# A change to a kernel

A Trainium2 kernel in raw Bass. Each change is traced through the code before it is run; then its result is given, and at the end why.

## The inputs

From the reference program:

~~~python
kernel_name = 'mk_conv_seq_d2_conv_nhwc512_r2_5fb94e'
~~~

The reference program's inputs, by name, type and shape:

~~~text
x: float32 [4, 32, 32, 256]
L0_conv_ln_g: float32 [256]
L0_conv_ln_b: float32 [256]
L0_conv_wq: float32 [256, 256]
L0_conv_bq: float32 [256]
L0_conv_wv: float32 [256, 256]
L0_conv_bv: float32 [256]
L0_conv_dw_w: float32 [256, 1, 7, 7]
L0_conv_dw_b: float32 [256]
L0_conv_pw_w: float32 [2, 256, 1, 1]
L0_conv_mq_w: float32 [256, 256]
L0_conv_mq_b: float32 [256]
L0_conv_mk_w: float32 [256, 256]
L0_conv_mk_b: float32 [256]
L0_conv_mv_w: float32 [256, 256]
L0_conv_mv_b: float32 [256]
L0_conv_mo_w: float32 [256, 256]
L0_conv_mo_b: float32 [256]
L0_conv_mlp_w: float32 [256, 256]
L0_conv_mlp_b: float32 [256]
L1_conv_w_theta: float32 [256, 32]
L1_conv_b_theta: float32 [32]
L1_conv_w_phi: float32 [256, 32]
L1_conv_b_phi: float32 [32]
L1_conv_w_g: float32 [256, 128]
L1_conv_b_g: float32 [128]
L1_conv_w_o: float32 [128, 256]
L1_conv_b_o: float32 [256]
L1_conv_sigma: float32 []
~~~

## The kernel

This version passes the check below. Parts that the changes do not touch are left out, as marked.

~~~python
from contextlib import ExitStack
import numpy as np
import concourse.bass as bass
from concourse import mybir
F32 = mybir.dt.float32
F32R = mybir.dt.float32r
I32 = mybir.dt.int32
ALU = mybir.AluOpType
ACT = mybir.ActivationFunctionType
AX = mybir.AxisListType
P = 128
B, H, W, C = 4, 32, 32, 256
HW = H * W
NT = HW // P
# ... lines 15 to 22 left out
NJ = HW // C
# ... lines 24 to 26 left out
UNITS = NHG * NJ
# ... lines 28 to 75 left out
FRONT_SLOTS = {"qimg0": 0, "qimg1": 1, "conv0": 2, "qh0": 4, "conv1": 3, "off": 4, "kh": 6, "qh1": 7}
FRONT_SLOTS_OF_1 = {"conv0": 1, "conv1": 2, "off": 3, "qh0": 4, "kh": 6, "qh1": 7}
FIRST_STEPS, LAST_STEPS = range(6), range(6, TAPS * TAPS)
def in_front(b, s, stage):
    slots_of = FRONT_SLOTS_OF_1 if b == 0 else FRONT_SLOTS
    return b + 1 < B and slots_of.get(stage) == s
def dense_order():
    order = [("qimg", 0, cb, jp) for cb in range(CB) for jp in range(2)]
    order += [("qh", 0, 0, hg) for hg in range(NHG)] + [("conv", 0, cb) for cb in range(CB)]
    order += [("qh", 0, 1, 0), ("off", 0), ("qh", 0, 1, 1)] + [("qimg", 1, 0, jp) for jp in range(2)]
    order += [("kh", 0)] + [("qimg", 1, 1, jp) for jp in range(2)]
    for b, s in slots():
# ... lines 88 to 93 left out
        if in_front(b, s, "off"):
            order += [("off", n)]
        if s == 0:
            order += [("den", mm)] * fin + [("o", mm, cb, jp) for cb in range(2) for jp in range(2)] * fin
            order += [("qimg", n, 0, jp) for jp in range(2)] * in_front(b, s, "qimg0")
# ... lines 99 to 107 left out
        if in_front(b, s, "conv0"):
            order += [("conv", n, 0)]
        if in_front(b, s, "conv1") and s == 2:
# ... lines 111 to 113 left out
        if in_front(b, s, "qh1"):
# ... lines 115 to 117 left out
        if in_front(b, s, "conv1") and s == 3:
            order += [("conv", n, 1)]
        if in_front(b, s, "qimg1"):
# ... lines 121 to 125 left out
        if in_front(b, s, "qh0"):
# ... lines 127 to 131 left out
        if in_front(b, s, "kh"):
# ... lines 133 to 163 left out
def build(nc, a, out):
# ... lines 165 to 168 left out
    with ctx:
# ... lines 170 to 204 left out
        xa = sb("xa", [P, NT, C])
        xln = sb("xln", [P, NT, C])
# ... lines 207 to 221 left out
        st1 = sb("st1", [P, NT, 6])
        mv1 = sb("mv1", [P, NT, 2])
        rs1 = sb("rs1", [P, NT])
# ... lines 225 to 232 left out
        z_all = sb("z_all", [P, 2, 2, NJ, C])
        z = [z_all[:, k] for k in range(2)]
        zn = sb("zn", [P, NJ, C])
        st2 = st1
        mv2 = sb("mv2", [P, NT, 2])
        rs2 = sb("rs2", [P, NT])
# ... lines 239 to 245 left out
        rd1 = sb("rd1", [P, NT])
# ... lines 247 to 287 left out
        ln1_stat = signal("ln1_stat", NT)
        ln1_aggr = signal("ln1_aggr", NT)
        ln1_log = signal("ln1_log", 1)
        ln1_dev = signal("ln1_dev", 1)
        ln1_scaled = signal("ln1_scaled", NT)
        xln_ready = signal("xln_ready", NT)
# ... lines 294 to 309 left out
        ln2_stat = signal("ln2_stat", NT)
        ln2_aggr = signal("ln2_aggr", NT)
        ln2_log = signal("ln2_log", 2)
        ln2_dev = signal("ln2_dev", 2)
        zn_done = signal("zn_done", NT)
# ... lines 315 to 380 left out
        def norm_tile(b, cb):
            return xa[:, 0:NJ] if b == B - 1 and cb else zn[:]
# ... lines 383 to 390 left out
        def by_rows_of(ps):
            return ps.rearrange("p a s -> p (a s)").rearrange("p (q j) -> p j q", j=NJ)
# ... lines 393 to 397 left out
        def _(sp):
            def load_a(b):
                if b:
                    sp.wait_ge(xln_ready.sem, xln_ready.at(b - 1, NT))
                rows = x_rows[b].rearrange("(t p) c -> p t c", p=P)
                for half in range(2):
                    sp.dma_start(xa[:, half * NJ:(half + 1) * NJ], rows[:, half * NJ:(half + 1) * NJ]
                                 ).then_inc(xa_in[half].sem, 16)
            def load_z(b):
# ... lines 407 to 414 left out
                sp.dma_start(z[b % 2], x_rows[b].rearrange("(k p j) c -> p k j c", k=2, j=NJ)).then_inc(z_in.sem, 16)
# ... lines 416 to 449 left out
            def store(b):
                rows = out_rows[b].rearrange("(k p j) c -> p k j c", k=2, j=NJ)
# ... lines 452 to 456 left out
            def slot(b, s):
                n, mm = b + 1, b - 2
                cur, front, fin = b < B, n < B, 0 <= mm < B
                if in_front(b, s, "qimg1"):
# ... lines 461 to 471 left out
                if in_front(b, s, "conv0") and b:
# ... lines 473 to 475 left out
                if in_front(b, s, "kh"):
# ... lines 477 to 497 left out
        def _(pe):
# ... lines 499 to 546 left out
            def q_image(b, cb):
                for jp in range(2):
                    ps = open_bank(dense, "qimg", b, cb, jp)
                    if cb == 0:
                        pe.wait_ge(xln_ready.sem, xln_ready.at(b, (jp + 1) * NJ))
# ... lines 552 to 570 left out
            def offsets(b):
                ps = open_bank(dense, "off", b)
                pe.wait_ge(conv_done.sem, conv_done.at(b, 1))
                read_by(dense, "conv", b, 1)
                for st in range(2):
                    for kt in range(CB):
                        ins = pe.matmul(ps[:, 0, 2 * st:2 * st + 2], gel[:, kt, st * P:(st + 1) * P], pw_c[:, kt:4:2],
                                        start=kt == 0, stop=kt == 1)
                close_bank(ins, dense, "off", b)
            def queries(b, half, groups=range(NHG)):
                for hg in groups:
                    ps = open_bank(dense, "qh", b, half, hg)
                    for kt in range(2):
                        ins = pe.matmul(ps[:].rearrange("p a s -> p (a s)"), w_qh[:, kt, hg * P:(hg + 1) * P],
                                        xln_tile(b)[:, kt:NT:2, half * P:(half + 1) * P], start=kt == 0, stop=kt == 1)
# ... lines 586 to 655 left out
            def turn_rows(b, cb):
                for kt in range(CB):
                    ps = open_bank(dense, "znt", b, cb, kt)
                    if kt == 0:
                        pe.wait_ge(zn_done.sem, zn_done.at(b, (cb + 1) * NJ))
                    for j in range(NJ):
# ... lines 662 to 666 left out
                    ps = open_bank(dense, "mlp", b, cb, jp)
                    if jp == 0:
                        read_by(dense, "znt", b, cb, 0)
                        read_by(dense, "znt", b, cb, 1)
                    for jj in range(2):
                        j = 2 * jp + jj
                        for kt in range(CB):
                            pe.matmul(ps[:, jj, :], turned_tile(b)[:, kt, cb * HALF + j * P:cb * HALF + (j + 1) * P],
                                      mlp[:, kt, :], start=kt == 0, stop=False)
                        ins = pe.matmul(ps[:, jj, :], ones_r[:], mlpb_hl[:], start=False, stop=True)
                    close_bank(ins, dense, "mlp", b, cb, jp)
            def turn_output(b, cb):
                for kt in range(CB):
                    ps = open_bank(dense, "yt", b, cb, kt)
                    if kt == 0:
                        pe.wait_ge(y_done.sem, y_done.at(b, 2 * cb + 2))
                    for j in range(NJ):
                        ins = pe.transpose(ps[:, j // 2, (j % 2) * P:(j % 2 + 1) * P],
                                           z[b % 2][:, cb, j, kt * P:(kt + 1) * P], ident)
                    close_bank(ins, dense, "yt", b, cb, kt)
            def project1(b, name, w, lh):
                ps = open_bank(dense, name, b, lh)
                for kt in range(CB):
                    read_by(dense, "yt", b, lh, kt)
                    ins = pe.matmul(ps[:].rearrange("p a s -> p (a s)"), w[:, kt, :],
                                    turned_tile(b)[:, kt, lh * HALF:(lh + 1) * HALF], start=kt == 0, stop=kt == 1)
                close_bank(ins, dense, name, b, lh)
            def scores1(b, lh):
                if lh == 0:
                    pe.wait_ge(ph_step.sem, ph_step.at(b, 4))
                    pe.wait_ge(th_lo.sem, th_lo.at(b, 2))
                open_bank(s_ring, "s1", b, lh)
                for n in range(4):
                    ins = pe.matmul(ps_s[:, n, :], th_st[0:96, n * S_ + lh * P:n * S_ + (lh + 1) * P],
                                    ph_st[0:96, :], start=True, stop=True)
                close_bank(ins, s_ring, "s1", b, lh)
            def max_rows1(b):
                ps = open_bank(dense, "mxt1", b)
                for lh in range(2):
                    read_by(s_ring, "s1", b, lh)
                    ins = pe.transpose(ps[0:4, 0, lh * P:(lh + 1) * P], mx1[:, lh, :], ident)
                close_bank(ins, dense, "mxt1", b)
            def shifted1(b, lh):
                if lh == 0:
                    pe.wait_ge(max1_in.sem, max1_in.at(b, 2))
                open_bank(t_ring, "t1", b, lh)
                for mt in range(2):
                    ins = pe.matmul(ps_t[:, 2 * mt:2 * mt + 2, :].rearrange("p a s -> p (a s)"),
                                    ph_st[0:98, mt * P:(mt + 1) * P], th_st[0:98, lh * HALF:(lh + 1) * HALF],
                                    start=True, stop=True)
                close_bank(ins, t_ring, "t1", b, lh)
            def project_g(b):
                ps = open_bank(dense, "gwo", b)
                pe.wait_ge(g_bias.sem, g_bias.at(b, 1))
                for mt in range(2):
                    ins = pe.matmul(ps[:, mt, :], g_pool[:, mt * P:(mt + 1) * P], w_o[:], start=True, stop=True)
                close_bank(ins, dense, "gwo", b)
            def sums1(b):
                ps = open_bank(dense, "den", b)
                for lh in range(2):
                    read_by(t_ring, "t1", b, lh)
                for mt in range(2):
                    for q in range(4):
                        rows = turned_tile(b)[:, mt].rearrange("p (cb j q r) -> p q cb j r", cb=2, q=4, j=NJ)[:, q]
                        ins = pe.matmul(ps[32 * q:32 * q + 32, 0, :], ones[:], rows, start=mt == 0, stop=mt == 1)
                close_bank(ins, dense, "den", b)
            def mix1(b, cb):
                for jp in range(2):
                    ps = open_bank(dense, "o", b, cb, jp)
                    if cb == 0 and jp == 0:
                        read_by(dense, "gwo", b)
                    for jj in range(2):
                        j = 2 * jp + jj
                        for mt in range(2):
                            ins = pe.matmul(ps[:, jj, :],
                                            turned_tile(b)[:, mt, cb * HALF + j * P:cb * HALF + (j + 1) * P],
                                            gwo[:, mt, :], start=mt == 0, stop=mt == 1)
                    close_bank(ins, dense, "o", b, cb, jp)
            def slot(b, s):
                n, m, mm = b + 1, b - 1, b - 2
# ... lines 747 to 752 stand in the diff
                    scores(b, s, 0)
                if unit_of(b, s, 2):
# ... lines 755 to 761 stand in the diff
                    mix1(mm, 0)
                    mix1(mm, 1)
                if s == 0 and cur:
                    scores(b, s, 0)
                if s == 0 and b == 0:
                    value_rows(b)
                if in_front(b, s, "qimg0"):
                    q_image(n, 0)
                if s == 0 and post:
                    turn_rows(m, 0)
                if s == 1 and post:
                    mlp_rows(m, 0)
                if s == 2 and cur and b:
                    value_rows(b)
                if s == 3 and post:
                    project(m, 1, 0)
                    project(m, 1, 1)
                    project1(m, "tp", w_tp, 0)
                if s == 4 and post:
                    turn_rows(m, 1)
                if in_front(b, s, "conv0"):
                    conv(n, 0, FIRST_STEPS if b == 0 else range(TAPS * TAPS))
                if in_front(b, s, "conv1") and b == 0:
                    conv(n, 1, FIRST_STEPS)
                if s == 6 and post:
                    project1(m, "tp", w_tp, 1)
                    project1(m, "g", w_g, 1)
                if s == 7 and post:
                    max_rows1(m)
                    project_g(m)
                if cur:
                    scores(b, s, 1)
                if unit_of(b, s, 2):
                    shifted(*unit_of(b, s, 2), 1)
                if in_front(b, s, "conv0") and b == 0:
                    conv(n, 0, LAST_STEPS)
                if in_front(b, s, "conv1"):
                    conv(n, 1, LAST_STEPS if b == 0 else range(TAPS * TAPS))
                if in_front(b, s, "qimg1"):
                    q_image(n, 1)
                if s == 2 and post:
                    turn_output(m, 0)
                if s == 3 and post:
                    project1(m, "g", w_g, 0)
                if in_front(b, s, "qh0"):
                    queries(n, 0)
                if s == 4 and post:
                    mlp_rows(m, 1)
                if s == 5 and post:
                    turn_output(m, 1)
                if s == 6 and post:
                    scores1(m, 0)
                if in_front(b, s, "kh"):
                    keys(n)
                if s == 6 and post:
                    scores1(m, 1)
                if s == 7:
                    if b == 0:
                        for_rest.wait(pe)
                    for lh in range(2):
                        project(b, 0, lh)
                        if post:
                            shifted1(m, lh)
            for_q.wait(pe)
            turn_weights(wq, ps_s[:, 0:2, :])
            setup_queries()
            q_image(0, 0)
            setup_vectors()
            q_image(0, 1)
            setup_bias()
            pe.wait_ge(setup_act, A_QUERY)
            queries(0, 0)
            pe.wait_ge(setup_pool, P_CONV)
            conv(0, 0)
            pe.wait_ge(setup_pool, P_CONV + 1)
            conv(0, 1)
            queries(0, 1, [0])
            offsets(0)
            queries(0, 1, [1])
            setup_values()
# ... lines 842 to 891 left out
        def _(act):
# ... lines 893 to 901 left out
            def row_deviation(b):
                with_exp()
                act.wait_ge(ln1_aggr.sem, ln1_aggr.at(b, NT))
# ... lines 905 to 907 left out
            def residual_deviation(b, cb):
                with_exp()
                rows = slice(cb * NJ, (cb + 1) * NJ)
                act.wait_ge(ln2_aggr.sem, ln2_aggr.at(b, (cb + 1) * NJ))
# ... lines 912 to 924 left out
            def offset_tanh(b):
                with_gelu()
                ps = await_bank(act, dense, "off", b)
                drain(act.activation(pos[:], ps[:, 0, 0:4], ACT.Tanh), dense, "off", b)
# ... lines 929 to 977 left out
            def output_turned(b, cb):
                for kt in range(CB):
                    ps = await_bank(act, dense, "yt", b, cb, kt)
                    drain(act.activation(
                        turned_tile(b)[:, kt, cb * HALF:(cb + 1) * HALF].rearrange("p (q j) -> p q j", j=NJ),
                        ps[:].rearrange("p a (c q) -> p q (a c)", c=2), ACT.Copy), dense, "yt", b, cb, kt)
            def theta_hi(b, lh):
                ps = await_bank(act, dense, "tp", b, lh)
                act.activation(th_st[0:3 * C8, lh * HALF:(lh + 1) * HALF].rearrange("p (j q) -> p j q", j=NJ),
# ... lines 987 to 997 left out
            def slot(b, s):
# ... lines 999 to 1002 left out
                if in_front(b, s, "off"):
                    offset_tanh(n)
                if in_front(b, s, "qh1"):
# ... lines 1006 to 1029 left out
                if in_front(b, s, "qh0"):
                    query_hi(n, 0)
                if in_front(b, s, "conv1"):
# ... lines 1033 to 1038 left out
                if in_front(b, s, "kh"):
# ... lines 1040 to 1110 left out
        def _(dve):
# ... lines 1112 to 1143 left out
            def row_stats(b, tiles=range(NT)):
                for t in tiles:
                    if t % NJ == 0:
                        dve.wait_ge(xa_in[t // NJ].sem, xa_in[t // NJ].at(b, 1))
                    dve.bn_stats(st1[:, t, :], xa[:, t, :]).then_inc(ln1_stat.sem, 1)
                if NT - 1 not in tiles:
                    return
                dve.wait_ge(ln1_stat.sem, ln1_stat.at(b, NT))
                for t in range(NT):
                    dve.bn_aggr(mv1[:, t, :], st1[:, t, :]).then_inc(ln1_aggr.sem, 1)
            def row_scale(b, tiles):
                if 0 in tiles:
                    dve.wait_ge(ln1_aggr.sem, ln1_aggr.at(b, NT))
# ... lines 1157 to 1159 left out
            def row_shift(b, tiles):
                dve.wait_ge(ln1_dev.sem, ln1_dev.at(b, 1))
                if b >= 2 and 0 in tiles:
                    for hg in range(NHG):
                        await_bank(dve, dense, "qh", 0 if b == 2 else b - 1, 1, hg)
                for t in tiles:
                    dve.wait_ge(ln1_scaled.sem, ln1_scaled.at(b, t + 1))
                    dve.scalar_tensor_tensor(xln_tile(b)[:, t, :], xa[:, t, :], rs1[:, t:t + 1], lnb_all[:],
                                             ALU.mult, ALU.add).then_inc(xln_ready.sem, 1)
            def row_norm(b, tiles):
                row_scale(b, tiles)
                row_shift(b, tiles)
# ... lines 1172 to 1197 left out
            def positions(b):
                k = dense.use("off", b)
                dve.wait_ge(k.drained, k.done)
                dve.scalar_tensor_tensor(pos[:], pos[:], POS_SCALE, refs, ALU.mult, ALU.add).then_inc(pos_step.sem, 1)
                dve.wait_ge(pos_step.sem, pos_step.at(b, 1))
                dve.tensor_scalar(base[:], pos[:], -0.5, 0.0, ALU.add, ALU.max).then_inc(pos_step.sem, 1)
                dve.wait_ge(pos_step.sem, pos_step.at(b, 2))
                dve.tensor_scalar(base[:], base[:], float(W - 2), ROUND, ALU.min, ALU.add).then_inc(pos_step.sem, 1)
                dve.wait_ge(pos_step.sem, pos_step.at(b, 3))
                dve.tensor_scalar(base[:], base[:], ROUND, None, ALU.subtract).then_inc(pos_step.sem, 1)
                dve.wait_ge(pos_step.sem, pos_step.at(b, 4))
                dve.scalar_tensor_tensor(rows[:], base[:, 0:4:2], float(W), base[:, 1:4:2], ALU.mult,
                                         ALU.add).then_inc(pos_step.sem, 1)
                dve.wait_ge(pos_step.sem, pos_step.at(b, 5))
                for below in range(2):
                    dve.tensor_scalar(row_of[:, below, :], rows[:], float(b * HW + below * W), float(C), ALU.add,
                                      ALU.mult).then_inc(row_done.sem, 1)
# ... lines 1215 to 1272 left out
            def residual(b, cb):
# ... lines 1274 to 1284 left out
                first, last = cb * NJ, (cb + 1) * NJ
# ... lines 1286 to 1288 left out
            def residual_norm(b, cb):
# ... lines 1290 to 1293 left out
                    dve.wait_ge(y_done.sem, y_done.at(b - 1, 4))
                for j in range(NJ):
                    n = cb * NJ + j
                    dve.tensor_scalar(norm_tile(b, cb)[:, j, :], z[b % 2][:, cb, j, :], mv2[:, n, 0:1], rs2[:, n:n + 1],
                                      ALU.subtract, ALU.mult).then_inc(zn_done.sem, 1)
            def outputs(b, cb):
                for jp in range(2):
                    k = dense.use("mlp", b, cb, jp)
                    part = z[b % 2][:, cb, 2 * jp:2 * jp + 2, :]
                    dve.wait_ge(k.drained, k.done)
                    dve.tensor_tensor(part, part, norm_tile(b, cb)[:, 2 * jp:2 * jp + 2, :], ALU.add).then_inc(y_done.sem, 1)
            def pooled(src, dst):
                return dve.tensor_reduce(
                    dst.rearrange("p (y x) -> p y x", x=W // 2),
                    src.rearrange("p a s -> p (a s)").rearrange("p (y i x k) -> p y x i k", i=2, k=2, x=W // 2),
                    AX.XY, ALU.max)
            def theta_phi(b, lh):
                ps = await_bank(dve, dense, "tp", b, lh)
                dve.wait_ge(th_hi.sem, th_hi.at(b, lh + 1))
                mid_rows, n = slice(C8, 2 * C8), slice(lh * HALF, (lh + 1) * HALF)
                part = th_st[mid_rows, n].rearrange("p (j q) -> p j q", j=NJ)
                dve.scalar_tensor_tensor(part, by_rows_of(ps[mid_rows]), bth_c[mid_rows], part.bitcast(F32), ALU.add,
                                         ALU.subtract).then_inc(th_lo.sem, 1)
                drain(pooled(ps[3 * C8:4 * C8], ph_pool[:, lh * P:(lh + 1) * P]), dense, "tp", b, lh)
            def g_rows(b, lh):
                ps = await_bank(dve, dense, "g", b, lh)
                drain(pooled(ps[:], g_pool[:, lh * P:(lh + 1) * P]), dense, "g", b, lh)
            def phi_parts(b):
                for lh in range(2):
                    k = dense.use("tp", b, lh)
                    dve.wait_ge(k.drained, k.done)
                bias = bph_c[2 * C8:3 * C8]
                for row in range(3):
                    dve.tensor_scalar(ph_st[row * C8:(row + 1) * C8], ph_pool, bias, None,
                                      ALU.add).then_inc(ph_step.sem, 1)
                dve.wait_ge(ph_step.sem, ph_step.at(b, 3))
                lo = ph_st[2 * C8:3 * C8]
                dve.scalar_tensor_tensor(lo, ph_pool, bias, lo.bitcast(F32), ALU.add,
                                         ALU.subtract).then_inc(ph_step.sem, 1)
            def g_biased(b):
                for lh in range(2):
                    k = dense.use("g", b, lh)
                    dve.wait_ge(k.drained, k.done)
                dve.tensor_scalar(g_pool[:], g_pool[:], bg_c, None, ALU.add).then_inc(g_bias.sem, 1)
            def maxima1(b, lh):
                await_bank(dve, s_ring, "s1", b, lh)
                drain(dve.tensor_reduce(mx1[:, lh, :], ps_s[:], AX.X, ALU.max), s_ring, "s1", b, lh)
            def maxima1_lo(b):
                ps = await_bank(dve, dense, "mxt1", b)
                dve.wait_ge(max1_hi.sem, max1_hi.at(b, 1))
                drain(dve.tensor_tensor(mx1_t[:, 1, :], ps[0:4, 0, :], mx1_t[:, 0, :].bitcast(F32), ALU.subtract),
                      dense, "mxt1", b)
            def g_projected(b):
                ps = await_bank(dve, dense, "gwo", b)
                drain(dve.tensor_tensor(gwo[:], ps[:], over_rows(bo_all, 2), ALU.add), dense, "gwo", b)
            def result_rows(b, cb):
                for jp in range(2):
                    ps = await_bank(dve, dense, "o", b, cb, jp)
                    for jj in range(2):
                        j = 2 * jp + jj
                        n = cb * NJ + j
                        part = z[b % 2][:, cb, j, :]
                        ins = dve.scalar_tensor_tensor(part, ps[:, jj, :], rd1[:, n:n + 1], part, ALU.mult, ALU.add)
                    drain(ins, dense, "o", b, cb, jp)
            def result(b):
                ps = await_bank(dve, dense, "den", b)
                drain(dve.transpose(rden1, ps[:, 0, :]), dense, "den", b)
                k = dense.use("den", b)
                dve.wait_ge(k.drained, k.done)
                dve.reciprocal(rd1[:], rden1[:, 0:S_:32]).then_inc(rd1_step.sem, 1)
                dve.wait_ge(rd1_step.sem, rd1_step.at(b, 1))
                dve.tensor_scalar(rd1[:], rd1[:], sigma[:], None, ALU.mult).then_inc(rd1_step.sem, 1)
                dve.wait_ge(rd1_step.sem, rd1_step.at(b, 2))
                result_rows(b, 0)
            def slot(b, s):
                n, m, mm = b + 1, b - 1, b - 2
                cur, front, post, fin = b < B, n < B, 0 <= m < B, 0 <= mm < B
                if unit_of(b, s, 1):
                    maxima_lo(*unit_of(b, s, 1))
                if in_front(b, s, "qh1"):
# ... lines 1374 to 1382 stand in the diff
                if s == 0 and fin:
                    result(mm)
                    result_rows(mm, 1)
                if s == 0 and cur:
                    maxima(b, s, 0)
# ... lines 1388 to 1394 stand in the diff
                if in_front(b, s, "conv0"):
                    conv_out(n, 0)
                if s == 3 and post:
                    residual(m, 1)
                    theta_phi(m, 0)
                if s == 6 and post:
                    theta_phi(m, 1)
                    phi_parts(m)
                if s == 7 and post:
                    maxima1_lo(m)
                if s == 7 and post:
                    g_projected(m)
                if cur:
                    maxima(b, s, 1)
                if s == 6 and post:
                    maxima1(m, 0)
                if s == 3 and post:
                    g_rows(m, 0)
                if in_front(b, s, "qh0"):
                    query_lo(n, 0)
                if s == 3 and post:
                    residual_norm(m, 1)
                if in_front(b, s, "off"):
                    corner_weights(n)
                if s == 4 and b and n + 1 < B:
                    row_stats(n + 1)
                if s in (3, 4) and b == 0:
                    row_stats(n + 1, range(NJ) if s == 3 else range(NJ, NT))
                if s == 5 and n + 1 < B:
                    row_scale(n + 1, range(NT) if b else range(NJ))
                if s == 6 and post:
                    g_rows(m, 1)
                    g_biased(m)
                if in_front(b, s, "kh"):
                    key_lo(n)
                if s == 6 and b == 0:
                    row_scale(n + 1, range(NJ, NT))
                if s == 6 and post:
                    maxima1(m, 1)
                if s == 7 and cur:
                    if b == 0:
# ... lines 1436 to 1442 stand in the diff
                normalise(m, UNITS - 3)
                result(m - 1)
                normalise(m, UNITS - 2)
                result_rows(m - 1, 1)
                normalise(m, UNITS - 1)
                residual(m, 1)
                outputs(m, 0)
                residual_norm(m, 1)
                theta_phi(m, 0)
                g_rows(m, 0)
                outputs(m, 1)
                theta_phi(m, 1)
                phi_parts(m)
                maxima1(m, 0)
                g_rows(m, 1)
                g_biased(m)
                maxima1(m, 1)
                maxima1_lo(m)
                g_projected(m)
                result(m)
                result_rows(m, 1)
            row_stats(0)
            for_norm.wait(dve)
            row_norm(0, range(NJ))
            row_norm(0, range(NJ, NT))
            setup_orders()
            for_image.wait(dve)
            dve.wait_ge(setup_pool, P_QPAD1)
            q_image(0, 0)
            setup_columns()
            q_image(0, 1)
            setup_bias()
            bias_row_parts()
            dve.wait_ge(setup_dve, D_BIAS)
            query_lo(0, 0)
            conv_out(0, 0)
            row_stats(1)
            row_scale(1, range(NT))
            for_q.wait(dve)
            positions(0)
            corner_weights(0)
            row_shift(1, range(NT))
            query_lo(0, 1)
            sampled(0)
            q_image(1, 0)
            setup_values()
            key_lo(0)
            q_image(1, 1)
            for b, s in slots():
                slot(b, s)
            tail(B - 1)
        @block.gpsimd
        def _(pool):
            def bias_rows(b):
                pool.wait_ge(z_in.sem, z_in.at(b, 1))
                for half in range(2):
                    for jp in range(2):
                        part = z[b % 2][:, half, 2 * jp:2 * jp + 2, :]
                        pool.tensor_tensor(part, part, over_rows(mob_all, 2), ALU.add).then_inc(z_biased.sem, 1)
            def max_row(b, u):
                hg, c0 = unit_at(u)
                for part in range(2):
                    if part == 0:
                        pool.wait_ge(max_hi.sem, max_hi.at(b, u + 1))
                    else:
                        k = dense.use("mxt", b, u)
                        pool.wait_ge(k.drained, k.done)
                    pool.dma_start(q_st[96 + part:97 + part, hg * HQ:(hg + 1) * HQ, c0:c0 + S_].bitcast(F32),
                                   mx_t[32 * part:32 * part + HQ, u % 2, :].bitcast(F32)).then_inc(max_in[u % 2].sem, 16)
            def outputs(b, cb):
                for jp in range(2):
                    k = dense.use("mlp", b, cb, jp)
                    part = z[b % 2][:, cb, 2 * jp:2 * jp + 2, :]
                    pool.wait_ge(k.drained, k.done)
                    pool.tensor_tensor(part, part, norm_tile(b, cb)[:, 2 * jp:2 * jp + 2, :], ALU.add).then_inc(y_done.sem, 1)
            def sampled(b):
                pool.wait_ge(ramp_step.sem, ramp_step.at(b, 6))
                for st in range(2):
                    pool.wait_ge(corners_in[st].sem, corners_in[st].at(b, 2))
                    if st == 0:
# ... lines 1523 to 1556 left out
            def slot(b, s):
# ... lines 1558 to 1560 left out
                if in_front(b, s, "off"):
# ... lines 1562 to 1585 left out
            pool.wait_ge(xln_ready.sem, xln_ready.at(0, NT))
# ... lines 1587 to 1624 left out
~~~

## The check

Each version is built for the chip and then run in the instruction-level simulator with its race detector on. The run must end, and the outputs must be finite and agree with the reference within bounds. A version can fail by a data race, a semaphore race, a deadlock, NaN or inf, wrong values, a read of memory that it has not written, or a refusal by the build. The simulator fills memory that was never written with NaN and refuses most reads of bytes that still belong to an earlier tile.

## Change 1, to the kernel above

~~~diff
--- before.py
+++ after.py
@@ -747,6 +747,8 @@
                 cur, post, fin = b < B, 0 <= m < B, 0 <= mm < B
                 if unit_of(b, s, 1):
                     max_rows(*unit_of(b, s, 1))
+                if in_front(b, s, "off") and b:
+                    offsets(n)
                 if in_front(b, s, "qh1"):
                     queries(n, 1)
                 if s and cur:
@@ -755,7 +757,7 @@
                     shifted(*unit_of(b, s, 2), 0)
                 if unit_of(b, s, 3):
                     values(*unit_of(b, s, 3))
-                if in_front(b, s, "off"):
+                if in_front(b, s, "off") and b == 0:
                     offsets(n)
                 if s == 0 and fin:
                     sums1(mm)
@@ -1374,9 +1376,11 @@
                     query_lo(n, 1)
                 if s and cur:
                     maxima(b, s, 0)
+                if in_front(b, s, "off") and b:
+                    positions(n)
                 if s == 2 and in_front(b, 1, "qimg1"):
                     q_image(n, 1)
-                if in_front(b, s, "off"):
+                if in_front(b, s, "off") and b == 0:
                     positions(n)
                 if unit_of(b, s, 3):
                     normalise(*unit_of(b, s, 3))
@@ -1388,7 +1392,8 @@
                 if s == 0 and post:
                     residual_norm(m, 0)
                 if in_front(b, s, "qimg0"):
-                    row_shift(n, range(NJ, NT))
+                    if b >= 2:
+                        row_shift(n, range(NJ, NT))
                     q_image(n, 0)
                 if s == (2 if b else 0) and cur:
                     value_rows(b)
@@ -1436,7 +1441,7 @@
                         for_rest.wait(dve)
                     residual(b, 0)
                 if s == 7 and n + 1 < B:
-                    row_shift(n + 1, range(NJ))
+                    row_shift(n + 1, range(NJ) if b else range(NT))
             def tail(m):
                 maxima_lo(m, UNITS - 1)
                 residual_norm(m, 0)
~~~

### Trace

**Step 1. The hunks in order.**
- PE `slot`: `offsets(n)` for b >= 1 moves ahead of `queries(n, 1)`, scores, shifted and values. It touches a dense PSUM bank, `gel`, `pw_c`, and `conv_done`.
- PE `slot`: the old place keeps `offsets(n)` for b == 0 only.
- DVE `slot`: `positions(n)` for b >= 1 moves ahead of the `q_image` of s == 2. It touches `pos`, `base`, `rows`, `row_of` and `pos_step`.
- DVE `slot`, qimg0 place: `row_shift(n, range(NJ, NT))` runs only for b >= 2. It touches `xa`, `rs1`, `xln_tile` and `xln_ready`.
- DVE `slot`, s == 7: `row_shift(n + 1, ...)` takes all 8 tiles when b == 0, else 4.
- `dense_order` is not changed.

**Step 2. How often and where offsets runs.**
`in_front(b, s, "off")` uses `FRONT_SLOTS_OF_1` for b == 0, so slot 3, and `FRONT_SLOTS` otherwise, so slot 4. It also needs b + 1 < 4. Thus offsets(1) runs at (0, 3) in the old place, offsets(2) at (1, 4) and offsets(3) at (2, 4) in the new place. At b = 3 none runs. The two guards `and b` and `and b == 0` are complementary, so each image gets exactly one call and one `close_bank`.

**Step 3. Does the dense ring still open in its listed order?**
`dense_order` places `("off", n)` after lines 88 to 93, which are left out, and before the s == 0 entries. In PE slot 4 the new order is max_rows (dense "mxt"), offsets, scores, shifted, values. Slot 4 has no qh1, since both tables put that in slot 7. Scores and shifted in the visible sibling functions use `s_ring` and `t_ring`, not dense.

The open question is `values`: would it take a dense bank listed before off? Its body is left out. The printed qh1 lines bear on this. PE opens `queries(n, 1)` before `values(...)` in slot 7, while the qh1 test in `dense_order` stands at line 114, well after line 93. If lines 88 to 93 listed a values bank, slot 7 would already open qh before values against a list saying the reverse. So the printed lines point to values not sharing that list, and off still follows mxt. The hidden lines leave some residual doubt.

**Step 4. Can the earlier offsets deadlock PE?**
It waits `conv_done.at(b, 1)` and `read_by(dense, "conv", b, 1)`. For b >= 1 `FRONT_SLOTS` gives conv1 slot 3, so PE issued all of `conv(n, 1, range(TAPS * TAPS))` in the previous slot. ACT handles conv1 in its slot 3 (the `in_front(b, s, "conv1")` branch), which precedes its slot 4 `offset_tanh`. DVE's conv branch is conv0, in slot 2.

For a cycle, something ahead of ACT's slot 3 conv work would have to need a PE slot 4 product issued after offsets. The visible ACT inputs for slot 3 come from PE slot 3 or earlier, among them the tp bank of `project1(m, "tp", w_tp, 0)` and shifted of slot 3. The mxt transposes of slot 4 still come before offsets. The bank that off reuses needs the drain of its earlier dense use, `conv(n, 1)` of slot 3, which ACT handles in its slot 3. That needs PE's slot 3 conv, already issued. No cycle appears; some ACT lines are unseen.

**Step 5. Data around off.**
`gel` is read after `conv_done` and `read_by(dense, "conv", b, 1)`, so its new content is complete; the move does not weaken these waits. Its next overwrite is a whole image later. `pos` is written by `offset_tanh`, whose place in ACT order is unchanged. For image 2 at (1, 4), the previous readers on DVE ran at (0, 3) in `positions(1)` and `corner_weights(1)`. Score maxima of many later units lie between, and ACT's work depends on them. The bank drain semaphore then gates `positions` through `k.drained`.

**Step 6. The positions move.**
For b >= 1 it runs at s == 4. The only block it jumps is guarded by `s == 2`. At s == 4 the DVE instruction stream is therefore the same as before: maxima(b, 4, 0), positions, normalise. For b == 0 it stays put. Nothing changes in `pos_step` counts.

**Step 7. Coverage of row_shift.**
Image 1 is shifted whole in the preamble. Image 2: at (0, 7), n + 1 = 2, tiles 0 to 7. At (1, 0) qimg0 is in front with n = 2, and b >= 2 is false, so nothing repeats. Image 3: at (1, 7), tiles 0 to 3; at (2, 0), n = 3, b >= 2 holds, tiles 4 to 7. At (2, 7) n + 1 = 4 is not below B. `FRONT_SLOTS_OF_1` has no qimg0, so b == 0 never reached the removed call. `xln_ready` gets 8 increments per image, all by DVE in image order.

**Step 8. Are tiles 4 to 7 of image 2 scaled by (0, 7)?**
`row_shift` waits `ln1_scaled.at(2, t + 1)` up to 8. For b == 0 the code runs `row_scale(n + 1, range(NJ))` at s == 5 and `row_scale(n + 1, range(NJ, NT))` at s == 6. Both are issued on DVE before slot 7, so the waits are not on later work of the same queue. `ln1_dev` is already awaited by the old first half. `rs1` and `xa` hold image 2 until `load_a(3)`, which waits `xln_ready.at(2, NT)`: all 8 shifts have read `xa` by completion when that count arrives.

**Step 9. May tiles 4 to 7 of the destination be overwritten that early?**
The guard `b >= 2 and 0 in tiles` is true for the single call, so it awaits `("qh", 0, 1, hg)` for both groups before any write. That matmul reads `xln_tile(b)[:, kt:NT:2, ...]` for kt 0 and 1, thus all eight tiles, not the first four alone. The Trainium skill's TensorE page states that MATMULs complete in program order, so the image-0 `q_image` and `queries(0, 0)` reads are finished too. `xln_tile` itself is left out; the guard names image 0 as the previous holder. Image 1's reads in slot 7, `queries(1, 1)`, likely concern another tile, since for b == 2 the guard names image 0 and not image 1.

**Step 10. Consumers that see a higher count sooner.**
PE `q_image(2, 0)` waits `xln_ready.at(2, (jp + 1) * NJ)`, a lower bound that stays right. SP may start `load_a(3)` earlier, into `xa`, whose image 2 readers are all counted. Its landing is gated for DVE `row_stats(3)` at (1, 4) by `xa_in`. `norm_tile` uses `xa` only for b == 3, much later. For DVE, moving four shifts ahead of slot 0 work delays it but adds no wait on PE slot 0 of b = 1.

**Step 11. Weighing.**
No operand, shape or buffer is new, so a build refusal is unlikely. The riskiest new access is the early write of `xln_tile(2)` tiles 4 to 7, closed by the `await_bank(dve, dense, "qh", 0 ...)` lines, which cover all tiles. The second risk is the dense list, whose lines 88 to 93 are unseen but constrained by qh1. The forecast is that the version passes.

Verdict before the run: it passes the check (chance of passing: 83 in 100).

### Result

The version passed the check. It also gave the right result on a Trainium2 chip.

## Why change 1 passed

A near version deadlocked:

~~~text
DeadlockException: Deadlock detected!
simulate(): machine quiescent with 23 timeline(s) still parked — deadlock:
  Core 0: PL is stuck at I-5167 (RegisterMove, just before kernel.py:1556): row_done (Sem132) is 4 and must be >= 5. Everything found on this c
~~~

From that version to this one:

~~~diff
--- before.py
+++ after.py
@@ -1377,4 +1377,6 @@
                 if s and cur:
                     maxima(b, s, 0)
+                if in_front(b, s, "off") and b:
+                    positions(n)
                 if s == 2 and in_front(b, 1, "qimg1"):
                     q_image(n, 1)
~~~

The move splits `positions` between two complementary guards. The place easiest to break is the pair on DVE: `if in_front(b, s, "off") and b:` and, after the `q_image` block, `if in_front(b, s, "off") and b == 0:`. The loop must reach one of them exactly once for each of images 1 to 3; image 0 is served before the loop by `positions(0)`.

Each `positions` call gives two increments of `row_done`, from `for below in range(2)`. The near version lacks the first guard, so only images 0 and 1 are served, which makes 2 × 2 = 4. Its message reads `row_done (Sem132) is 4 and must be >= 5`: Pool waits for the first row of image 2, which nothing ever computes. The rule, from code and message, is that a wait is met only if some issued instruction makes its increments.

With both guards, (0, 3), (1, 4) and (2, 4) serve images 1, 2 and 3, and the count reaches 8. At s == 4 the jumped `if s == 2` block is empty, so DVE's order there is unchanged.

The widened shift is kept safe by `if b >= 2 and 0 in tiles:`, which awaits both last query banks of image 0, whose matmuls read all eight tiles; `if b >= 2:` prevents a repeat at (1, 0).

The trace in hindsight. The forecast was right. Step 6 decided the `positions` move and step 7 the shift coverage, eight tiles per image. Step 6 counted `pos_step` but left out `row_done`, the semaphore on which the near version hung; the one-call-per-image argument still covers it. Step 3 rested on the left-out part of `dense_order` and an inference from the query lines; step 4 had unseen ACT lines; step 9 took the holder of `xln_tile` from the guard. The pass settles these for the simulator, and the right result on the chip agrees with it.

To carry over. When a guarded call is split into a moved copy and a remaining copy, list the images each guard serves, and multiply by the increments per call to compare with what the waiting engine needs.
